# A change to a kernel

A Trainium2 kernel in Tile for eight cores. Each change is traced through the code before it is run; then its result is given, and at the end why.

## The inputs

From the reference program:

~~~python
kernel_name = 'mk_early_fusion_d1_tok_img512_r4_732556'
~~~

The reference program's inputs, by name, type and shape, before any split over the cores:

~~~text
x: bfloat16 [16, 2, 104, 104]
txt: bfloat16 [16, 512, 128]
L0_tok_gamma: bfloat16 [10, 104, 104]
L0_tok_beta: bfloat16 [10, 104, 104]
L0_tok_W: bfloat16 [128, 10, 8, 8]
L0_tok_b: bfloat16 [128]
L0_attn_log_decay: bfloat16 [128]
L0_attn_mix_w: bfloat16 [128, 128]
L0_attn_mix_b: bfloat16 [128]
L0_ffn_Wg: bfloat16 [128, 8]
L0_ffn_Wgu: bfloat16 [8, 128, 512]
L0_ffn_bgu: bfloat16 [8, 512]
L0_ffn_Wd: bfloat16 [8, 256, 128]
L0_ffn_bd: bfloat16 [8, 128]
~~~

## The kernel

This version passes the check below. Parts that the changes do not touch are left out, as marked.

~~~python
from concourse import bass, mybir
F32 = mybir.dt.float32
BF16 = mybir.dt.bfloat16
ACTF = mybir.ActivationFunctionType
ALU = mybir.AluOpType
AX = mybir.AxisListType
NE = 8
GROUPS = [list(range(8))]
def input_shard_spec():
    ax = ("core_a", "core_b", "hbm")
    return {"x": (ax, None, None, None), "txt": (ax, None, None)}
def kernel(tc, ins, outs):
    nc = tc.nc
    x, txt = ins["x"], ins["txt"]
    gamma, beta = ins["L0_tok_gamma"], ins["L0_tok_beta"]
    W, tok_b = ins["L0_tok_W"], ins["L0_tok_b"]
    ld, mixw, mixb = ins["L0_attn_log_decay"], ins["L0_attn_mix_w"], ins["L0_attn_mix_b"]
    Wg, Wgu, bgu = ins["L0_ffn_Wg"], ins["L0_ffn_Wgu"], ins["L0_ffn_bgu"]
    Wd, bd = ins["L0_ffn_Wd"], ins["L0_ffn_bd"]
    out = outs[0]
    with (
        tc.sbuf_pool(name="const", bufs=1) as cp,
        tc.sbuf_pool(name="work", bufs=2) as wp,
        tc.psum_pool(name="ps", bufs=2) as pp,
        tc.tile_pool(name="dram", bufs=1, space=bass.MemoryType.DRAM) as dp,
    ):
        XS = cp.tile([104, 3, 4, 112], BF16, name="XS")
        GB = cp.tile([104, 2, 10, 104], BF16, name="GB")
        Wn = cp.tile([128, 10, 8, 8], BF16, name="Wn")
        TX = cp.tile([128, 2, 4, 128], BF16, name="TX")
        ldb = cp.tile([128, 128], BF16, name="ldb")
        cols = cp.tile([128, 3], BF16, name="cols")
        mwn = cp.tile([128, 128], BF16, name="mwn")
        wg_n = cp.tile([128, NE], BF16, name="wg_n")
        wgr = cp.tile([128, NE, 512], BF16, name="wgr")
# ... lines 36 to 49 stand in the diff
                                fill=0.0, base=0, channel_multiplier=1)
        xh_ = x[:].rearrange("b c h w -> h (b c) w")
        dma = [
# ... lines 53 to 69 stand in the diff
            (nc.sync, bdp[0:NE], bd[:, :]),
        ]
        EN = mybir.EngineType
        order = tc.manual_schedule(engines={EN.SP, EN.Activation, EN.PE, EN.DVE, EN.Pool})
        order.__enter__()
        for eng, dst, src in dma:
            eng.dma_start(out=dst, in_=src)
        def warm(n):
            wt = pp.tile([128, 512], F32, tag="acc", bufs=1, name="warm")
            for k in range(n):
                nc.tensor.matmul(wt[:, 0:256], lhsT=ones_b[:, 0:128], rhs=ones_b[:, 0:256], start=True, stop=True)
        warm(17)
        mh = cp.tile([128, 4], F32, name="mh")
        nc.gpsimd.memset(mh[:], -0.5)
        Aw = cp.tile([104, 2, 128], BF16, name="Aw")
        nc.gpsimd.memset(Aw[:, 1], -2.0)
        nc.gpsimd.affine_select(out=Aw[:, 1], in_=Aw[:, 1], pattern=[[0, 128]], compare_op=ALU.is_ge, fill=-1.0,
                                base=-4, channel_multiplier=1)
        nc.gpsimd.affine_select(out=Aw[:, 1], in_=Aw[:, 1], pattern=[[0, 128]], compare_op=ALU.is_ge, fill=-1.0,
                                base=99, channel_multiplier=-1)
        idf = cp.tile([128, 128], F32, name="idf")
        nc.vector.tensor_copy(out=idf[:], in_=idb[:])
        nc.vector.tensor_scalar(out=Aw[:, 0], in0=Aw[:, 1], scalar1=-2.0, scalar2=1.0, op0=ALU.mult, op1=ALU.add)
        nt = cp.tile([128, 6], F32, name="nt")
        nc.gpsimd.iota(nt[:, 0:4], pattern=[[-1, 4]], base=-169, channel_multiplier=-4,
                       allow_small_or_imprecise_dtypes=True)
        nc.gpsimd.iota(nt[:, 4:6], pattern=[[-128, 2]], base=0, channel_multiplier=-1,
                       allow_small_or_imprecise_dtypes=True)
        spb = cp.tile([128, 128], F32, name="spb")
        spc = cp.tile([128, 1], F32, name="spc")
        ps = cp.tile([128, 6, 128], BF16, name="ps")
        pt = cp.tile([128, 681], F32, name="pt")
        it = cp.tile([128, 512 + 169], F32, name="it")
        XG = cp.tile([104, 4, 13, 10, 8], BF16, name="XG")
        XT = cp.tile([80, 4, 13, 104], BF16, name="XT")
        SQ = cp.tile([104, 4, 104], BF16, name="SQ")
        st = cp.tile([128, 2, 2], F32, name="st")
        sm = cp.tile([128, 8], F32, name="sm")
        Wp = cp.tile([128, 8, 10, 8], BF16, name="Wp")
        WT = cp.tile([80, 8, 128], BF16, name="WT")
        colf = cp.tile([128, 3], F32, name="colf")
        cG = cp.tile([128, 169], F32, name="cG")
        cB = cp.tile([128, 169], F32, name="cB")
        hT = cp.tile([128, 384], F32, name="hT")
# ... lines 114 to 119 stand in the diff
                                  in_=GB[:, k].rearrange("p c (t w) -> p c t w", w=8))
        SH = [(0, 4), (1, 0), (1, 8), (2, 0), (2, 8)]
        def patch_mult(b, s_):
            rb, o = SH[s_]
            nc.vector.tensor_tensor(
# ... lines 125 to 134 stand in the diff
                r.append((k, lo, hi, pxt))
            return r
        def patch_out(eng, k, lo, hi, pxt):
            if eng is nc.scalar:
                nc.scalar.activation(out=XT[:, k, lo:hi], in_=pxt[0:80, 0:hi - lo], func=ACTF.Copy)
            else:
                eng.tensor_copy(out=XT[:, k, lo:hi], in_=pxt[0:80, 0:hi - lo])
        def stat_mm(src):
            pst = pp.tile([128, 4, 104], F32, tag="m", name="pst")
            nc.tensor.matmul(pst[:], lhsT=Aw[:, 0], rhs=src, start=True, stop=False, skip_group_check=True)
            nc.tensor.matmul(pst[:, :, 0:4], lhsT=Aw[:, 1], rhs=src[:, :, 0:4], start=False, stop=False,
                             skip_group_check=True)
            nc.tensor.matmul(pst[:, :, 100:104], lhsT=Aw[:, 1], rhs=src[:, :, 100:104], start=False, stop=True,
                             skip_group_check=True)
            return pst
        def stat_sum(k, pst):
            nc.vector.tensor_reduce(out=st[:, k], in_=pst[:].rearrange("p (b c) w -> p b (c w)", b=2), axis=AX.X,
                                    op=ALU.add)
        NPIX = 10.0 * 104 * 104
        def stat_fin():
            nc.vector.tensor_scalar(out=sm[:, 0:2], in0=st[:, 0], scalar1=1.0 / NPIX, scalar2=None, op0=ALU.mult)
            nc.vector.tensor_tensor(out=sm[:, 6:8], in0=sm[:, 0:2], in1=sm[:, 0:2], op=ALU.mult)
            nc.vector.tensor_scalar(out=sm[:, 2:4], in0=st[:, 1], scalar1=1.0 / NPIX, scalar2=1e-7, op0=ALU.mult,
                                    op1=ALU.add)
            nc.vector.tensor_tensor(out=sm[:, 2:4], in0=sm[:, 2:4], in1=sm[:, 6:8], op=ALU.subtract)
            nc.gpsimd.tensor_tensor(out=sm[:, 4:6], in0=sm[:, 2:4], in1=mh[:, 0:2], op=ALU.pow)
        def conv(dst, k, n):
            for q in range(8):
                nc.tensor.matmul(dst.rearrange("p b (y t) -> p b y t", t=13), lhsT=WT[:, q],
                                 rhs=XT[:, k:k + n].rearrange("p b t (y h) -> p b y t h", h=8)[:, :, :, :, q],
                                 start=q == 0, stop=q == 7)
        def ln_tiles(key):
            return (wp.tile([128, 4, 6], F32, tag="bs", name="bs" + key),
                    wp.tile([128, 4, 2], F32, tag="mv", bufs=3, name="mv" + key),
                    wp.tile([128, 4], F32, tag="ve", name="ve" + key),
                    wp.tile([128, 4], F32, tag="rs", bufs=3, name="rs" + key))
        def ln_stats(src, ln, lo, hi):
            bs, mv, ve, rs = ln
            for i in range(lo, hi):
                nc.vector.bn_stats(out=bs[:, i], in_=src[:, i])
            for i in range(lo, hi):
                nc.vector.bn_aggr(out=mv[:, i], in_=bs[:, i])
            nc.vector.tensor_scalar(out=ve[:, lo:hi], in0=mv[:, lo:hi, 1], scalar1=1e-5, scalar2=None, op0=ALU.add)
            nc.gpsimd.tensor_tensor(out=rs[:, lo:hi], in0=ve[:, lo:hi], in1=mh[:, lo:hi], op=ALU.pow)
        def neg_mean(eng, ln, lo, hi, key):
            nm = wp.tile([128, 4], F32, tag="nm", name="nm" + key)
            if eng is nc.vector:
                eng.scalar_tensor_tensor(out=nm[:, lo:hi], in0=ln[1][:, lo:hi, 0], scalar=-1.0, in1=ln[3][:, lo:hi],
                                         op0=ALU.mult, op1=ALU.mult)
            else:
                eng.tensor_tensor(out=nm[:, lo:hi], in0=ln[1][:, lo:hi, 0], in1=ln[3][:, lo:hi], op=ALU.mult)
                eng.tensor_scalar(out=nm[:, lo:hi], in0=nm[:, lo:hi], scalar1=-1.0, scalar2=None, op0=ALU.mult)
            return nm
        def apply_act(dst, src, ln, nm, lo, hi):
            for i in range(lo, hi):
                nc.scalar.activation(out=dst(i), in_=src(i), func=ACTF.Identity, scale=ln[3][:, i:i + 1],
                                     bias=nm[:, i:i + 1])
# ... lines 192 to 203 stand in the diff
            nc.tensor.transpose(out=ph[:, 1], in_=hP[:, b], identity=idf[:])
            return ph
        def image_center(b, ph, ln):
            xh = wp.tile([128, 2, 128], F32, tag="xh", name="xhI")
            for i in range(2):
                nc.vector.scalar_tensor_tensor(out=xh[:, i], in0=ph[:, i], scalar=ln[1][:, i, 0:1], in1=ps[:, 4 + i],
                                               op0=ALU.subtract, op1=ALU.mult)
            return xh
        def image_u(b, xh, ln):
            for i in range(2):
                nc.vector.tensor_scalar(out=uI[b][:, i], in0=xh[:, i], scalar1=ln[3][:, i:i + 1], scalar2=None,
                                        op0=ALU.mult)
        def image_carry(b):
            pca = pp.tile([128, 1], F32, tag="m", name="pca")
            for i in range(2):
                nc.tensor.matmul(pca[:], lhsT=uI[b][:, i], rhs=ones_b[:, 0:1], start=i == 0, stop=i == 1)
            return pca
        def text_tr(b, tag, n):
            ptt = pp.tile([128, 512], BF16, tag=tag, bufs=n, name="ptt")
            for j in range(4):
                nc.tensor.transpose(out=ptt[:, j * 128:(j + 1) * 128], in_=TX[:, b, j], identity=idb[:])
            return ptt
        def text_cum(b, tag, n):
            pc = pp.tile([128, 512], F32, tag=tag, bufs=n, name=f"pcT{b}")
            for j in range(4):
                nc.tensor.matmul(pc[:], lhsT=uT[b][:, j], rhs=trit[:, j].rearrange("p a b -> p (a b)"), start=j == 0,
                                 stop=j == 3)
# ... lines 231 to 241 stand in the diff
            def __init__(self, key, tiles, N, hterm):
                self.key, self.tiles, self.N, self.hterm, self.n = key, tiles, N, hterm, len(tiles)
                n = self.n
                self.y = cp.tile([128, n * 128], BF16, name="y" + key)
                self.x2 = cp.tile([128, 4, 128], BF16, name="x2" + key)
                self.cb = cp.tile([128, 4, 128], BF16, name="cb" + key)
                self.h2 = cp.tile([128, 4, 128], F32, name="h2" + key)
                self.xb = cp.tile([128, N], BF16, name="xb" + key)
                self.cT = cp.tile([128, N], BF16, name="cT" + key)
                self.bc = cp.tile([128, NE, N], BF16, name="bc" + key)
                self.cD = dp.tile([NE, N], BF16, name="cD" + key)
                self.o = cp.tile([128, n, 128], BF16, name="o" + key)
                self.ln = None
            def init(self):
                nc.gpsimd.memset(self.x2[:, :, 0:1], 1.0)
                nc.gpsimd.memset(self.cb[:], 0.0)
            def mix_h(self, tag, nb):
                self.pm = pp.tile([128, 4, 128], F32, tag=tag, bufs=nb, name="pm" + self.key)
                self.pl = pp.tile([128, 4, NE], F32, tag=tag, bufs=nb, name="pl" + self.key)
                for dst, rb, rf in ((self.pm, idb[:], idf[:]), (self.pl, wg_n[:], wgf[:])):
                    for i in range(self.n):
                        lh, r = self.hterm(i, rb, rf)
                        nc.tensor.matmul(dst[:, i], lhsT=lh, rhs=r, start=i == 0, stop=False, skip_group_check=True)
                        nc.tensor.matmul(dst[:, i], lhsT=MBC[:], rhs=rb, start=False, stop=False,
                                         skip_group_check=True)
            def mix_y(self, lo, hi):
                for i in range(lo, hi):
                    nc.tensor.matmul(self.pm[:, i], lhsT=self.y[:, i * 128:(i + 1) * 128], rhs=mwT[:], start=False,
                                     stop=i == self.n - 1, skip_group_check=True)
            def gate_y(self):
                for i in range(self.n):
                    for r in (Mh, Ml):
                        nc.tensor.matmul(self.pl[:, i], lhsT=self.y[:, i * 128:(i + 1) * 128], rhs=r[:], start=False,
                                         stop=i == self.n - 1 and r is Ml, skip_group_check=True)
            def stats(self, lo, hi):
                if self.ln is None:
                    self.ln = ln_tiles("2" + self.key)
                ln_stats(self.pm, self.ln, lo, hi)
            def norm_dve(self, lo, hi):
                for i in range(lo, hi):
                    nc.vector.tensor_scalar(out=self.x2[:, i, 1:128], in0=self.pm[:, i, 1:128],
                                            scalar1=self.ln[1][:, i, 0:1], scalar2=self.ln[3][:, i:i + 1],
                                            op0=ALU.subtract, op1=ALU.mult)
            def norm_act(self, nm, lo, hi):
                apply_act(lambda i: self.x2[:, i, 1:128], lambda i: self.pm[:, i, 1:128], self.ln, nm, lo, hi)
            def gate1(self, eng):
                n, B = self.n, [128, self.n, NE]
                lg, mx, hs, dl, mk = (wp.tile([128, 4, w], F32, tag=t, name=t + self.key)[:, 0:n]
                                      for t, w in (("lg", NE), ("mx", 8), ("hs", 1), ("dl", NE), ("mk", NE)))
                self.g = lg, mx, hs, dl, mk
                eng.tensor_tensor(out=mk, in0=self.ln[1][:, 0:n, 0:1].to_broadcast(B),
                                  in1=sWg[:].rearrange("p (o c) -> p o c", o=1).to_broadcast(B), op=ALU.mult)
# ... lines 294 to 296 left out
            def gate2(self, eng):
                n, B = self.n, [128, self.n, NE]
                lg, mx, hs, dl, mk = self.g
                eng.tensor_tensor(out=hs, in0=mx[:, :, 0:1], in1=mx[:, :, 1:2], op=ALU.add)
                eng.tensor_scalar(out=hs, in0=hs, scalar1=0.5, scalar2=None, op0=ALU.mult)
                eng.tensor_tensor(out=dl, in0=lg, in1=hs.to_broadcast(B), op=ALU.subtract)
                eng.tensor_tensor(out=dl, in0=dl,
                                  in1=self.ln[3][:, 0:n].rearrange("p (a o) -> p a o", o=1).to_broadcast(B),
                                  op=ALU.mult)
                nc.scalar.activation(out=dl, in_=dl, func=ACTF.Tanh)
                nc.vector.tensor_tensor(out=mk, in0=lg, in1=mx[:, :, 1:2].to_broadcast(B), op=ALU.is_ge)
            def gate3(self, eng):
                lg, mx, hs, dl, mk = self.g
                eng.tensor_scalar(out=dl, in0=dl, scalar1=0.5, scalar2=0.5, op0=ALU.mult, op1=ALU.add)
                eng.tensor_tensor(out=self.cb[:, 0:self.n, 0:NE], in0=dl, in1=mk, op=ALU.mult)
            def tr(self, src, tag, nb):
                p = pp.tile([128, 512], BF16, tag=tag, bufs=nb, name="px" + self.key)
                for i, (o, m) in enumerate(self.tiles):
                    nc.tensor.transpose(out=p[:, o:o + m], in_=src[0:m, i], identity=idb[0:m, 0:m])
                return p
            def xb_out(self, p):
                nc.scalar.activation(out=self.xb[:], in_=p[:, 0:self.N], func=ACTF.Copy)
            def h2_out(self):
                nc.scalar.activation(out=self.h2[:, 0:self.n], in_=self.pm[:, 0:self.n], func=ACTF.Copy)
            def cT_out(self, p):
                nc.vector.tensor_copy(out=self.cT[:], in_=p[:, 0:self.N])
            def bounce(self, lo):
                nc.sync.dma_start(out=self.cD[:], in_=self.cT[0:NE, :])
                for e in range(lo, NE, 2):
                    nc.sync.dma_start(out=self.bc[:, e:e + 2], in_=self.cD[e:e + 2, :].partition_broadcast(128))
# ... lines 327 to 332 stand in the diff
        pst1 = stat_mm(SQ[:])
        patch_mult(0, 0)
# ... lines 335 to 405 stand in the diff
        Mh = cp.tile([128, NE], BF16, name="Mh")
# ... lines 407 to 457 stand in the diff
        GT[0].norm_act(nm2, 2, 4)
        GT[0].gate2(nc.vector)
        sel = cp.tile([128, 4, 128], BF16, name="sel")
        nc.gpsimd.tensor_copy(out=sel[:], in_=idb[:, 0:4].rearrange("p (e o) -> p e o", o=1).to_broadcast([128, 4, 128]))
        pf = [fold_mm(e) for e in (4, 5)]
# ... lines 463 to 473 stand in the diff
            g = pp.tile([128, 512], F32, tag="g", name="g" + G.key)
            nc.tensor.matmul(g[:, 0:G.N], lhsT=wgu[:, e, c * 128:c * 128 + 128], rhs=G.xb[:], start=True, stop=True)
            s = wp.tile([128, 512], BF16, tag="s", bufs=3, name="s" + G.key)
# ... lines 477 to 487 stand in the diff
                    nc.scalar.activation(out=pbs[:, 0:G.N], in_=pb[:, 0:G.N], func=ACTF.Copy)
                    nc.gpsimd.tensor_tensor(out=xc[:, 0:G.N], in0=pbs[:, 0:G.N], in1=G.xb[:], op=ALU.mult)
            else:
                nc.gpsimd.tensor_tensor(out=xc[:, 0:G.N], in0=G.bc[:, e], in1=G.xb[:], op=ALU.mult)
            xcs[G.key, e] = xc
        def u_mm(k):
            G, e, c = units[k]
            u = pp.tile([128, 512], F32, tag="u", bufs=3, name="u" + G.key)
            nc.tensor.matmul(u[:, 0:G.N], lhsT=wgu[:, e, 256 + c * 128:384 + c * 128], rhs=xcs[G.key, e][:, 0:G.N],
                             start=True, stop=True)
            h = wp.tile([128, 512], BF16, tag="h", bufs=4, name="h" + G.key)
            nc.vector.tensor_tensor(out=h[:, 0:G.N], in0=u[:, 0:G.N], in1=gs.pop(k)[:, 0:G.N], op=ALU.mult)
            hs_[k] = h
        def d_mm(k):
            G, e, c = units[k]
            if e == 0 and c == 0:
                G.acc = pp.tile([128, 4, 128], F32, tag="acc", bufs=1, name="acc" + G.key)
                for i, (o, m) in enumerate(G.tiles):
                    nc.tensor.matmul(G.acc[0:m, i], lhsT=G.cT[:, o:o + m], rhs=bdp[:], start=i == 0, stop=False,
                                     skip_group_check=True)
            h = hs_.pop(k)
            last = e == NE - 1 and c == 1
            for i, (o, m) in enumerate(G.tiles):
                nc.tensor.matmul(G.acc[0:m, i], lhsT=h[:, o:o + m], rhs=wd[:, e, c], start=False,
                                 stop=last and i == G.n - 1, skip_group_check=True)
            if last:
# ... lines 514 to 520 stand in the diff
        def gather(dst, src):
            with tc.collective(replica_groups=GROUPS, shared_outs=[dst[:]], sems=1) as cc:
                (recv,) = cc.sems
                cc.remote_dma_broadcast_einops(dst[:], src, remote_sem=recv, repeat="R p f -> S p R f")
                cc.wait_inc(recv, 16, acquire=[dst[:]])
        def send_text(b):
            gather(aT[b], GT[b].o[:].rearrange("p i c -> p (i c)"))
            nc.sync.dma_start(
                out=out[:].rearrange("(r b) t c -> b r t c", b=2)[b, :, 169:681].rearrange("r (p j) c -> p r (j c)", j=4),
                in_=aT[b][:])
        def send_image():
            gather(aI, GI.o[:].rearrange("p i c -> p (i c)"))
            for (b, t0, t1, i, p0, p1) in ((0, 0, 128, 0, 0, 128), (0, 128, 169, 1, 0, 41), (1, 0, 87, 1, 41, 128),
                                           (1, 87, 169, 2, 0, 82)):
                nc.sync.dma_start(out=ov[b, t0:t1], in_=aI[p0:p1, :, i * 128:(i + 1) * 128])
        GT[0].send = lambda: send_text(0)
        GT[1].send = lambda: send_text(1)
        GI.send = send_image
        S = {}
# ... lines 540 to 571 stand in the diff
                                           op0=ALU.add, op1=ALU.mult)
        def pre_6(G):
            G.mix_h("m", 2)
# ... lines 575 to 598 stand in the diff
                                        compare_op=ALU.is_ge, fill=0.0, base=-128 * i, channel_multiplier=-1)
            nc.gpsimd.memset(GI.y[:, 338:384], 0.0)
            GI.init()
        def i_1():
            S["pc"] = pp.tile([128, 2, 169], F32, tag="m", name="pcI")
            for b in range(2):
                for i in range(2):
                    nc.tensor.matmul(S["pc"][:, b], lhsT=uI[b][:, i], rhs=tri[:, i], start=b == 0 and i == 0,
                                     stop=b == 1 and i == 1, skip_group_check=True)
# ... lines 608 to 641 stand in the diff
~~~

## The check

Each version is built for the chip and then run in the instruction-level simulator with its race detector on. The run must end, and the outputs must be finite and agree with the reference within bounds. A version can fail by a data race, a semaphore race, a deadlock, NaN or inf, wrong values, a read of memory that it has not written, or a refusal by the build. The simulator fills memory that was never written with NaN and refuses most reads of bytes that still belong to an earlier tile. Tile gives a tile its slot at its first write; tiles of one tag take their slots in the order in which the code first writes them, while other ready work may be reordered; a deadlock over slots is found when the kernel is built.

## Change 1, to the kernel above

~~~diff
--- before.py
+++ after.py
@@ -36,14 +36,12 @@
         wgu = cp.tile([128, NE, 512], BF16, name="wgu")
         wd = cp.tile([128, NE, 2, 128], BF16, name="wd")
         bdp = cp.tile([128, 128], BF16, name="bdp")
-        bgp = cp.tile([128, 512], BF16, name="bgp")
         nc.vector.memset(XS[96:104, 1], 0.0)
         nc.vector.memset(XS[0:4, 2], 0.0)
         nc.gpsimd.memset(XS[:, :, :, 0:4], 0.0)
         nc.gpsimd.memset(XS[:, :, :, 108:112], 0.0)
         ones_b = cp.tile([128, 512], BF16, name="ones_b")
         nc.vector.memset(ones_b[:], 1.0)
-        nc.gpsimd.memset(bgp[:], 0.0)
         nc.gpsimd.memset(bdp[:], 0.0)
         idb = cp.tile([128, 128], BF16, name="idb")
         nc.gpsimd.affine_select(out=idb[:], in_=ones_b[:, 0:128], pattern=[[-1, 128]], compare_op=ALU.is_equal,
@@ -53,17 +51,16 @@
             (nc.scalar, GB[:, 0], gamma[:].rearrange("c h w -> h c w")),
             (nc.sync, XS[:, 0, :, 4:108], xh_),
             (nc.sync, ldb[:], ld[:].partition_broadcast(128)),
+            (nc.sync, cols[:, 0:1], ld[:].rearrange("(p o) -> p o", o=1)),
             (nc.scalar, GB[:, 1], beta[:].rearrange("c h w -> h c w")),
             (nc.sync, XS[0:100, 1, :, 4:108], xh_[4:104]),
             (nc.sync, XS[4:104, 2, :, 4:108], xh_[0:100]),
             (nc.sync, Wn[:].rearrange("e c h w -> e (c h w)"), W[:].rearrange("e c h w -> e (c h w)")),
             (nc.sync, TX[:], txt[:].rearrange("b (p j) c -> p b j c", j=4)),
-            (nc.sync, cols[:, 0:1], ld[:].rearrange("(p o) -> p o", o=1)),
             (nc.sync, cols[:, 1:2], tok_b[:].rearrange("(p o) -> p o", o=1)),
             (nc.sync, cols[:, 2:3], mixb[:].rearrange("(p o) -> p o", o=1)),
             (nc.sync, mwn[:], mixw[:, :]),
             (nc.sync, wg_n[:], Wg[:, :]),
-            (nc.sync, bgp[0:NE], bgu[:, :]),
             (nc.sync, wgr[:, 0:4], Wgu[0:4].rearrange("e d h -> d e h")),
             (nc.sync, wgr[:, 4:8], Wgu[4:8].rearrange("e d h -> d e h")),
             (nc.sync, wd[:], Wd[:].rearrange("e (c h) d -> h e c d", c=2)),
@@ -114,6 +111,7 @@
         hP = cp.tile([128, 2, 128], F32, name="hP")
         cc_ = cp.tile([128, 2, 169], F32, name="cc_")
         carry = cp.tile([128, 2], F32, name="carry")
+        dum = cp.tile([128, 1], F32, name="dum")
         X0 = XS[:, 0, :, 4:108]
         def patch_copy(k):
             nc.gpsimd.tensor_copy(out=XG[:, 2 + k].rearrange("p t c w -> p c t w"),
@@ -125,10 +123,10 @@
                 out=XG[:, b, :, 2 * s_:2 * s_ + 2].rearrange("p t c w -> p c t w"),
                 in0=XS[:, rb, 2 * b:2 * b + 2, o:o + 104].rearrange("p c (t w) -> p c t w", w=8),
                 in1=GB[:, 0, 2 * s_:2 * s_ + 2].rearrange("p c (t w) -> p c t w", w=8), op=ALU.mult)
-        def patch_tr(k):
+        def patch_tr(k, tags):
             r = []
-            for lo, hi in ((0, 7), (7, 13)):
-                pxt = pp.tile([128, 7, 104], BF16, tag="u", bufs=3, name="pxt")
+            for (lo, hi), (tag, nb) in zip(((0, 7), (7, 13)), tags):
+                pxt = pp.tile([128, 7, 104], BF16, tag=tag, bufs=nb, name="pxt")
                 for t in range(lo, hi):
                     nc.tensor.transpose(out=pxt[0:80, t - lo], in_=XG[:, k, t].rearrange("p c w -> p (c w)"),
                                         identity=idb[0:104, 0:104])
@@ -192,12 +190,14 @@
         uI = [cp.tile([128, 2, 128], BF16, name=f"uI{b}") for b in range(2)]
         uT = [cp.tile([128, 4, 128], BF16, name=f"uT{b}") for b in range(2)]
         TT = cp.tile([128, 2, 512], BF16, name="TT")
-        def image_h(b, pxc):
+        def image_c(b):
             nc.vector.scalar_tensor_tensor(out=cc_[:, b], in0=cG[:], scalar=sm[:, 6 + b:7 + b], in1=cB[:],
                                            op0=ALU.mult, op1=ALU.add)
+        def image_h(b, pxc):
             nc.vector.scalar_tensor_tensor(out=hT[:, b * 169:(b + 1) * 169], in0=pxc[:, 0],
                                            scalar=sm[:, 4 + b:5 + b], in1=cc_[:, b], op0=ALU.mult, op1=ALU.add)
-            nc.scalar.activation(out=hP[:, b, 0:41], in_=hT[:, b * 169 + 128:b * 169 + 169], func=ACTF.Copy)
+            nc.vector.scalar_tensor_tensor(out=hP[:, b, 0:41], in0=pxc[:, 0, 128:169], scalar=sm[:, 4 + b:5 + b],
+                                           in1=cc_[:, b, 128:169], op0=ALU.mult, op1=ALU.add)
         def image_tr(b):
             ph = pp.tile([128, 2, 128], F32, tag="m", name="ph")
             nc.tensor.transpose(out=ph[:, 0], in_=hT[:, b * 169:b * 169 + 128], identity=idf[:])
@@ -231,11 +231,12 @@
             return pc
         def fold_mm(e):
             pf = pp.tile([128, 512], F32, tag="u", bufs=3, name="pf")
-            nc.tensor.matmul(pf[:], lhsT=fold[:], rhs=wgr[:, e], start=True, stop=False)
-            nc.tensor.matmul(pf[:], lhsT=se0[:, e], rhs=bgp[:], start=False, stop=True)
+            nc.tensor.matmul(pf[:], lhsT=fold[:], rhs=wgr[:, e], start=True, stop=True)
             return pf
         def fold_out(e, pf):
             nc.scalar.activation(out=wgu[:, e], in_=pf[:], func=ACTF.Copy)
+            if e % 4 == 3:
+                nc.sync.dma_start(out=wgu[0:1, e - 3:e + 1], in_=bgu[e - 3:e + 1].rearrange("(o e) h -> o e h", o=1))
         TIL = [(128 * j, 128) for j in range(4)]
         TII = [(0, 128), (128, 128), (256, 82)]
         class Group:
@@ -327,6 +328,7 @@
         GT = [Group(f"T{b}", TIL, 512, lambda i, rb, rf, b=b: (TT[:, b, i * 128:(i + 1) * 128], rb))
               for b in range(2)]
         GI = Group("I", TII, 338, lambda i, rb, rf: (hT[:, i * 128:(i + 1) * 128], rf))
+        U, GG, MM, AC = ("u", 3), ("g", 2), ("m", 2), ("acc", 1)
         patch_copy(0)
         nc.vector.tensor_tensor(out=SQ[:], in0=X0, in1=X0, op=ALU.mult)
         pst0 = stat_mm(X0)
@@ -335,71 +337,77 @@
         patch_mult(1, 0)
         stat_sum(0, pst0)
         nc.scalar.activation(out=spb[:], in_=ldb[:], func=ACTF.Softplus, scale=-1.0)
+        nc.scalar.activation(out=spc[:], in_=cols[:, 0:1], func=ACTF.Softplus, scale=-1.0)
+        nc.scalar.activation(out=dum[:], in_=mh[:, 0:1], func=ACTF.Exp)
         warm(2)
-        tg = patch_tr(2)
-        nc.gpsimd.iota(it[:, 512:681], pattern=[[1, 169]], base=-680, channel_multiplier=0,
-                       allow_small_or_imprecise_dtypes=True)
+        tg = patch_tr(2, (U, U))
+        nc.gpsimd.memset(hP[:], 0.0)
+        nc.gpsimd.memset(hT[:, 338:384], 0.0)
         patch_copy(1)
-        for s_ in (1, 2):
-            patch_mult(0, s_)
-        for s_ in (3, 4):
+        for s_ in range(1, 5):
             patch_mult(0, s_)
         patch_out(nc.scalar, *tg[0])
         patch_out(nc.scalar, *tg[1])
-        warm(4)
-        tb = patch_tr(3)
-        ti = patch_tr(0)
-        patch_out(nc.scalar, *tb[0])
-        patch_out(nc.vector, *tb[1])
+        warm(2)
+        tb = patch_tr(3, (U, AC))
+        ti = patch_tr(0, (GG, GG))
         stat_sum(1, pst1)
         nc.gpsimd.tensor_copy(out=Wp[:], in_=Wn[:].rearrange("e c h w -> e h c w"))
         patch_out(nc.vector, *ti[0])
-        patch_out(nc.scalar, *ti[1])
-        nc.scalar.activation(out=spc[:], in_=cols[:, 0:1], func=ACTF.Softplus, scale=-1.0)
+        patch_out(nc.scalar, *tb[0])
+        patch_out(nc.scalar, *tb[1])
+        pw = pp.tile([128, 8, 128], BF16, tag="m", name="pw")
+        for k in range(8):
+            nc.tensor.transpose(out=pw[0:80, k], in_=Wp[:, k].rearrange("e c w -> e (c w)"), identity=idb[:])
+        patch_out(nc.vector, *ti[1])
+        nc.vector.tensor_copy(out=WT[:], in_=pw[0:80])
         stat_fin()
-        pw = []
-        for q in range(2):
-            pw.append(pp.tile([128, 4, 128], BF16, tag="g", name="pw"))
-            for k in range(4):
-                nc.tensor.transpose(out=pw[q][0:80, k], in_=Wp[:, q * 4 + k].rearrange("e c w -> e (c w)"),
-                                    identity=idb[:])
-        for q in range(2):
-            nc.vector.tensor_copy(out=WT[:, q * 4:q * 4 + 4], in_=pw[q][0:80])
-        nc.vector.scalar_tensor_tensor(out=sm[:, 6:8], in0=sm[:, 0:2], scalar=-1.0, in1=sm[:, 4:6], op0=ALU.mult,
-                                       op1=ALU.mult)
-        nc.gpsimd.iota(it[:, 0:512], pattern=[[1, 4], [4, 128]], base=-511, channel_multiplier=0,
-                       allow_small_or_imprecise_dtypes=True)
-        nc.vector.tensor_copy(out=colf[:], in_=cols[:])
         pgb = pp.tile([128, 2, 169], F32, tag="g", name="pgb")
         conv(pgb[:], 2, 2)
         pxc0 = pp.tile([128, 1, 169], F32, tag="g", name="pxc")
         conv(pxc0[:], 0, 1)
-        for i in (4, 5, 0, 1):
-            nc.scalar.activation(out=ps[:, i], in_=spb[:], func=ACTF.Exp, scale=nt[:, i:i + 1])
-        lnT0 = ln_tiles("T0")
-        ln_stats(TX[:, 0], lnT0, 0, 4)
-        nc.gpsimd.memset(hP[:], 0.0)
-        nc.gpsimd.memset(hT[:, 338:384], 0.0)
-        nc.scalar.activation(out=cG[:], in_=pgb[:, 0], func=ACTF.Copy)
-        nc.scalar.activation(out=cB[:], in_=pgb[:, 1], func=ACTF.Identity, bias=colf[:, 1:2])
+        nc.vector.tensor_copy(out=colf[:], in_=cols[:])
         trit = cp.tile([128, 4, 4, 128], BF16, name="trit")
-        for j in range(4):
+        def text_mask(j):
             nc.gpsimd.affine_select(out=trit[:, j].rearrange("p a b -> p (a b)"), in_=ones_b[:],
                                     pattern=[[1, 4], [4, 128]], compare_op=ALU.is_ge, fill=0.0, base=-j,
                                     channel_multiplier=-4)
-        ptt = text_tr(0, "u", 3)
+        lnT0 = ln_tiles("T0")
+        ln_stats(TX[:, 0], lnT0, 0, 4)
+        nc.gpsimd.iota(it[:, 0:512], pattern=[[1, 4], [4, 128]], base=-511, channel_multiplier=0,
+                       allow_small_or_imprecise_dtypes=True)
+        nc.gpsimd.iota(it[:, 512:681], pattern=[[1, 169]], base=-680, channel_multiplier=0,
+                       allow_small_or_imprecise_dtypes=True)
+        nc.vector.scalar_tensor_tensor(out=sm[:, 6:8], in0=sm[:, 0:2], scalar=-1.0, in1=sm[:, 4:6], op0=ALU.mult,
+                                       op1=ALU.mult)
+        for i in (4, 5):
+            nc.scalar.activation(out=ps[:, i], in_=spb[:], func=ACTF.Exp, scale=nt[:, i:i + 1])
+        nc.scalar.activation(out=cG[:], in_=pgb[:, 0], func=ACTF.Copy)
+        nc.scalar.activation(out=cB[:], in_=pgb[:, 1], func=ACTF.Identity, bias=colf[:, 1:2])
+        for i in (0, 1):
+            nc.scalar.activation(out=ps[:, i], in_=spb[:], func=ACTF.Exp, scale=nt[:, i:i + 1])
+        ptt = text_tr(0, "m", 2)
         for s_ in range(1, 5):
             patch_mult(1, s_)
+        image_c(0)
         image_h(0, pxc0)
+        nmT0 = neg_mean(nc.vector, lnT0, 0, 4, "T0")
+        xhb = [wp.tile([128, 4, 128], BF16, tag="xhb", name=f"xhT{b}") for b in range(2)]
+        apply_act(lambda i: xhb[0][:, i], lambda i: TX[:, 0, i], lnT0, nmT0, 0, 2)
         for i in (2, 3):
             nc.scalar.activation(out=ps[:, i], in_=spb[:], func=ACTF.Exp, scale=nt[:, i:i + 1])
-        nmT0 = neg_mean(nc.vector, lnT0, 0, 4, "T0")
-        xhb = wp.tile([128, 4, 128], BF16, tag="xhb", name="xhT0")
-        apply_act(lambda i: xhb[:, i], lambda i: TX[:, 0, i], lnT0, nmT0, 0, 4)
+        apply_act(lambda i: xhb[0][:, i], lambda i: TX[:, 0, i], lnT0, nmT0, 2, 4)
+        t1i = patch_tr(1, (U, U))
+        warm(2)
         ph0 = image_tr(0)
-        t1i = patch_tr(1)
+        text_mask(0)
+        lnT1 = ln_tiles("T1")
+        for i in (0, 1):
+            nc.vector.bn_stats(out=lnT1[0][:, i], in_=TX[:, 1, i])
         lnI0 = ln_tiles("I0")
         ln_stats(ph0, lnI0, 0, 2)
+        for j in (1, 2, 3):
+            text_mask(j)
         xI0 = image_center(0, ph0, lnI0)
         mwT = cp.tile([128, 128], BF16, name="mwT")
         MBC = cp.tile([128, 128], BF16, name="MBC")
@@ -407,51 +415,51 @@
         Ml = cp.tile([128, NE], BF16, name="Ml")
         sWg = cp.tile([128, NE], F32, name="sWg")
         wgf = cp.tile([128, NE], F32, name="wgf")
-        nc.gpsimd.tensor_copy(out=MBC[:], in_=cols[:, 2:3].to_broadcast([128, 128]))
-        nc.gpsimd.tensor_copy(out=wgf[:], in_=wg_n[:])
-        pmw = pp.tile([128, 128], BF16, tag="m", name="pmw")
+        pmw = pp.tile([128, 128], BF16, tag="g", name="pmw")
         nc.tensor.transpose(out=pmw[:], in_=mwn[:], identity=idb[:])
-        nc.vector.tensor_copy(out=mwT[:], in_=pmw[:])
-        pM = pp.tile([128, 2, NE], F32, tag="m", name="pM")
+        pM = pp.tile([128, 2, NE], F32, tag="g", name="pM")
         nc.tensor.matmul(pM[:, 0], lhsT=mwn[:], rhs=wg_n[:], start=True, stop=True)
         nc.tensor.matmul(pM[:, 1], lhsT=ones_b[:, 0:128], rhs=wg_n[:], start=True, stop=True)
-        nc.vector.tensor_tensor(out=uT[0][:], in0=xhb[:], in1=ps[:, 0:4], op=ALU.mult)
+        warm(4)
+        nc.vector.tensor_tensor(out=uT[0][:, 0:2], in0=xhb[0][:, 0:2], in1=ps[:, 0:2], op=ALU.mult)
+        nc.vector.tensor_copy(out=mwT[:], in_=pmw[:])
+        nc.vector.tensor_copy(out=Mh[:], in_=pM[:, 0])
+        nc.vector.tensor_tensor(out=uT[0][:, 2:4], in0=xhb[0][:, 2:4], in1=ps[:, 2:4], op=ALU.mult)
         image_u(0, xI0, lnI0)
-        nc.vector.tensor_copy(out=Mh[:], in_=pM[:, 0])
         nc.vector.tensor_tensor(out=Ml[:], in0=pM[:, 0], in1=Mh[:], op=ALU.subtract)
         nc.vector.tensor_copy(out=sWg[:], in_=pM[:, 1])
         nc.scalar.activation(out=TT[:, 0], in_=ptt[:], func=ACTF.Copy)
         nc.scalar.activation(out=pt[:, 0:512], in_=it[:, 0:512], func=ACTF.Exp, scale=spc[:])
+        nc.gpsimd.tensor_copy(out=MBC[:], in_=cols[:, 2:3].to_broadcast([128, 128]))
+        nc.gpsimd.tensor_copy(out=wgf[:], in_=wg_n[:])
         GT[0].init()
         fold = cp.tile([128, 128], BF16, name="fold")
         nc.gpsimd.tensor_copy(out=fold[:], in_=idb[:])
         nc.gpsimd.memset(fold[0:1, :], -1.0)
         nc.gpsimd.memset(fold[:, 0:1], 0.0)
-        se0 = cp.tile([128, NE, 128], BF16, name="se0")
-        nc.gpsimd.memset(se0[:], 0.0)
-        nc.gpsimd.tensor_copy(out=se0[:, :, 0:1], in_=idb[:, 0:NE].rearrange("p (e o) -> p e o", o=1))
         pc0 = text_cum(0, "g", 2)
         pca0 = image_carry(0)
         nc.vector.tensor_copy(out=carry[:, 0:1], in_=pca0[:])
-        patch_out(nc.scalar, *t1i[0])
         GT[0].mix_h("m", 2)
         for h in (0, 256):
             nc.vector.scalar_tensor_tensor(out=GT[0].y[:, h:h + 256], in0=pc0[:, h:h + 256], scalar=carry[:, 0:1],
                                            in1=pt[:, h:h + 256], op0=ALU.add, op1=ALU.mult)
-        pf = [fold_mm(e) for e in (0, 1)]
+        patch_out(nc.scalar, *t1i[0])
+        patch_out(nc.scalar, *t1i[1])
+        nc.scalar.activation(out=pt[:, 512:681], in_=it[:, 512:681], func=ACTF.Exp, scale=spc[:])
+        nc.scalar.activation(out=dum[:], in_=mh[:, 0:1], func=ACTF.Silu)
+        pf = [fold_mm(0)]
         GT[0].mix_y(0, 2)
         GT[0].mix_y(2, 4)
         GT[0].gate_y()
-        patch_out(nc.scalar, *t1i[1])
-        for e in (0, 1):
-            fold_out(e, pf[e])
+        fold_out(0, pf[0])
         GT[0].stats(0, 2)
         GT[0].stats(2, 4)
         pxc1 = pp.tile([128, 1, 169], F32, tag="g", name="pxc")
         conv(pxc1[:], 1, 1)
-        pf = [fold_mm(e) for e in (2, 3)]
-        for e in (2, 3):
-            fold_out(e, pf[e - 2])
+        pf = [fold_mm(e) for e in (1, 2, 3)]
+        for e in (1, 2, 3):
+            fold_out(e, pf[e - 1])
         GT[0].gate1(nc.vector)
         GT[0].norm_dve(0, 2)
         nm2 = neg_mean(nc.vector, GT[0].ln, 0, 4, "2T0")
@@ -463,11 +471,12 @@
         px = GT[0].tr(GT[0].x2, "u", 3)
         GT[0].xb_out(px)
         GT[0].gate3(nc.vector)
+        image_c(1)
         image_h(1, pxc1)
-        for e in (4, 5):
-            fold_out(e, pf[e - 4])
+        for i in (2, 3):
+            nc.vector.bn_stats(out=lnT1[0][:, i], in_=TX[:, 1, i])
         units = [(G, e, c) for G in (GT[0], GT[1], GI) for e in range(NE) for c in range(2)]
-        NSEL = {"T0": 4, "T1": 0, "I": 0}
+        NSEL = {"T0": 4, "T1": 2, "I": 2}
         gs, hs_, xcs, pbs = {}, {}, {}, {}
         def g_mm(k):
             G, e, c = units[k]
@@ -477,11 +486,11 @@
             nc.scalar.activation(out=s[:, 0:G.N], in_=g[:, 0:G.N], func=ACTF.Silu)
             gs[k] = s
         def xc_make(G, e):
-            xc = wp.tile([128, 512], BF16, tag="xc", bufs=3, name="xc" + G.key)
+            xc = wp.tile([128, 512], BF16, tag="xc", bufs=4, name="xc" + G.key)
             if e < NSEL[G.key]:
                 pb = pp.tile([128, 512], F32, tag="m", name="pb" + G.key)
                 nc.tensor.matmul(pb[:, 0:G.N], lhsT=sel[:, e], rhs=G.cT[:], start=True, stop=True)
-                if e == 0:
+                if G.key == "T0" and e < 2:
                     nc.vector.tensor_tensor(out=xc[:, 0:G.N], in0=pb[:, 0:G.N], in1=G.xb[:], op=ALU.mult)
                 else:
                     pbs = wp.tile([128, 512], BF16, tag="pbs", name="pbs" + G.key)
@@ -514,7 +523,6 @@
                 for lo, hi, m in ((0, 4, 128),) if G.n == 4 else ((0, 2, 128), (2, 3, 82)):
                     nc.vector.tensor_tensor(out=G.o[0:m, lo:hi], in0=G.acc[0:m, lo:hi], in1=G.h2[0:m, lo:hi],
                                             op=ALU.add)
-                G.send()
         aI = cp.tile([128, 8, 384], BF16, name="aI")
         aT = [cp.tile([128, 8, 512], BF16, name=f"aT{b}") for b in range(2)]
         ov = out[:].rearrange("(r b) t c -> b t r c", b=2)
@@ -540,32 +548,30 @@
         def t1_0():
             nc.gpsimd.memset(GI.o[:], 0.0)
             GT[0].bounce(4)
-            GT[0].h2_out()
             S["ph"] = image_tr(1)
-            S["lnT"] = ln_tiles("T1")
-            S["pf"] = [fold_mm(6)]
-            fold_out(6, S["pf"][0])
+            for i in range(4):
+                nc.vector.bn_aggr(out=lnT1[1][:, i], in_=lnT1[0][:, i])
+            nc.vector.tensor_scalar(out=lnT1[2][:], in0=lnT1[1][:, :, 1], scalar1=1e-5, scalar2=None, op0=ALU.add)
+            nc.gpsimd.tensor_tensor(out=lnT1[3][:], in0=lnT1[2][:], in1=mh[:], op=ALU.pow)
+            for e in (4, 5):
+                fold_out(e, pf[e - 4])
         def t1_1():
             S["lnI"] = ln_tiles("I1")
             ln_stats(S["ph"], S["lnI"], 0, 2)
             S["xh"] = image_center(1, S["ph"], S["lnI"])
+            S["nm"] = neg_mean(nc.vector, lnT1, 0, 4, "T1")
+            GT[1].init()
         def t1_2():
-            ln_stats(TX[:, 1], S["lnT"], 0, 4)
+            apply_act(lambda i: xhb[1][:, i], lambda i: TX[:, 1, i], lnT1, S["nm"], 0, 2)
             image_u(1, S["xh"], S["lnI"])
-            S["pf"] = [fold_mm(7)]
-            fold_out(7, S["pf"][0])
-            GT[1].init()
+            S["ptt"] = text_tr(1, "m", 2)
+            nc.scalar.activation(out=TT[:, 1], in_=S["ptt"][:], func=ACTF.Copy)
+            GT[0].h2_out()
         def t1_3():
-            S["nm"] = neg_mean(nc.vector, S["lnT"], 0, 4, "T1")
+            apply_act(lambda i: xhb[1][:, i], lambda i: TX[:, 1, i], lnT1, S["nm"], 2, 4)
             S["pca"] = image_carry(1)
             nc.vector.tensor_copy(out=carry[:, 1:2], in_=S["pca"][:])
-            S["xhb"] = wp.tile([128, 4, 128], BF16, tag="xhb", name="xhT1")
-            apply_act(lambda i: S["xhb"][:, i], lambda i: TX[:, 1, i], S["lnT"], S["nm"], 0, 2)
-            S["ptt"] = text_tr(1, "m", 2)
-            nc.scalar.activation(out=TT[:, 1], in_=S["ptt"][:], func=ACTF.Copy)
-        def t1_4():
-            apply_act(lambda i: S["xhb"][:, i], lambda i: TX[:, 1, i], S["lnT"], S["nm"], 2, 4)
-            nc.vector.tensor_tensor(out=uT[1][:], in0=S["xhb"][:], in1=ps[:, 0:4], op=ALU.mult)
+            nc.vector.tensor_tensor(out=uT[1][:], in0=xhb[1][:], in1=ps[:, 0:4], op=ALU.mult)
         def t1_5():
             S["pc"] = text_cum(1, "m", 2)
             nc.vector.scalar_tensor_tensor(out=GT[1].y[:], in0=S["pc"][:], scalar=carry[:, 1:2], in1=pt[:, 0:512],
@@ -575,24 +581,27 @@
         def pre_7(G):
             G.mix_y(0, G.n)
             G.gate_y()
+        def pre_7b(G):
             G.stats(0, G.n)
         def pre_8(G):
+            S["nm"] = neg_mean(nc.gpsimd, G.ln, 0, G.n, "2" + G.key)
             G.gate1(nc.gpsimd)
-            S["nm"] = neg_mean(nc.gpsimd, G.ln, 0, G.n, "2" + G.key)
         def pre_9(G):
             G.gate2(nc.gpsimd)
             G.norm_act(S["nm"], 0, 2)
         def pre_10(G):
             G.norm_act(S["nm"], 2, G.n)
             G.gate3(nc.gpsimd)
+        def pre_10b(G):
             G.h2_out()
         def pre_11(G):
             S["px"] = G.tr(G.x2, "m", 2)
+            S["pcb"] = G.tr(G.cb, "m", 2)
+        def pre_12(G):
+            G.cT_out(S["pcb"])
             G.xb_out(S["px"])
-        def pre_12(G):
-            S["pcb"] = G.tr(G.cb, "m", 2)
-            G.cT_out(S["pcb"])
-            G.bounce(0)
+            G.bounce(2)
+        tri = cp.tile([128, 2, 169], BF16, name="tri")
         def i_0():
             for i in range(2):
                 nc.gpsimd.affine_select(out=tri[:, i], in_=ones_b[:, 0:169], pattern=[[1, 169]],
@@ -608,34 +617,41 @@
             nc.vector.tensor_tensor(
                 out=GI.y[:, 0:338].rearrange("p (b t) -> p b t", b=2), in0=S["pc"][:],
                 in1=pt[:, 512:681].rearrange("p (o t) -> p o t", o=1).to_broadcast([128, 2, 169]), op=ALU.mult)
-        tri = cp.tile([128, 2, 169], BF16, name="tri")
-        nc.scalar.activation(out=pt[:, 512:681], in_=it[:, 512:681], func=ACTF.Exp, scale=spc[:])
         def pre(G):
-            return [lambda f=f: f(G) for f in (pre_6, pre_7, pre_8, pre_9, pre_10, pre_11, pre_12)]
+            return [lambda f=f: f(G) for f in (pre_6, pre_7, pre_7b, pre_8, pre_9, pre_10, pre_10b, pre_11, pre_12)]
+        def f_last():
+            f = [fold_mm(e) for e in (6, 7)]
+            for e in (6, 7):
+                fold_out(e, f[e - 6])
         extra = {}
-        steps = [t1_0, t1_1, t1_2, t1_3, t1_4, t1_5] + pre(GT[1])
-        for k, f in enumerate(steps):
-            extra[k] = f
+        for k, f in enumerate([t1_0, t1_1, t1_2, t1_3, t1_5] + pre(GT[1])):
+            extra.setdefault(k, []).append(f)
+        extra[6].append(f_last)
         for k, f in enumerate([i_0, i_1] + pre(GI)):
-            extra[17 + k] = f
+            extra.setdefault(17 + k, []).append(f)
+        extra.setdefault(29, []).append(lambda: GT[0].send())
+        extra.setdefault(37, []).append(lambda: GT[1].send())
         g_mm(0)
         g_mm(1)
-        pcb = GT[0].tr(GT[0].cb, "m", 2)
+        pcb = GT[0].tr(GT[0].cb, "u", 3)
         GT[0].cT_out(pcb)
-        xc_make(GT[0], 0)
+        for e in range(3):
+            xc_make(GT[0], e)
         for k in range(len(units) + 2):
             if k < len(units):
                 G, e, c = units[k]
                 if k + 1 < len(units) and k:
                     g_mm(k + 1)
-                if c == 0:
-                    if e + 1 < NE:
-                        xc_make(G, e + 1)
-                    elif k + 2 < len(units):
-                        xc_make(units[k + 2][0], 0)
+                if c == 0 and (k or e == 0):
+                    if e + 2 < NE:
+                        if k:
+                            xc_make(G, e + 2)
+                    elif k + 4 < len(units):
+                        xc_make(units[k + 4][0], units[k + 4][1])
                 u_mm(k)
             if k >= 2:
                 d_mm(k - 2)
-            if k in extra:
-                extra[k]()
+            for f in extra.get(k, ()):
+                f()
+        GI.send()
         order.__exit__(None, None, None)
~~~

### Trace

1. The hunks in order.
 - `bgp` and its memset and load go. The `cols[:, 0:1]` load moves up, and a `dum` tile is added.
 - `patch_tr` takes tags. `image_h` is split into `image_c` and `image_h`, and `hP` is now written on the Vector engine from `pxc`.
 - `fold_mm` becomes one matmul. `fold_out` adds a DMA of `bgu` into row 0 of `wgu` at e = 3 and e = 7.
 - The head is reordered: one `pw` bank on tag m, `text_mask`, an early `lnT1`, both `xhb` tiles, and `pmw`/`pM` on tag g. `se0` is gone, and `fold_out` of 4 and 5 is deferred.
 - `NSEL` becomes 4, 2, 2, and `xc` gets 4 buffers.
 - The two text sends move into `extra`, and `GI.send()` comes after the driver loop. `t1_4` goes, `pre` grows from 7 to 9 stages, and the bounce starts at 2.
 - The driver loop makes `xc` two experts ahead instead of one.

2. Bias path. `fold[:, 0:1]` is 0, so row 0 of `pf` is 0, and the old `se0` matmul put `bgu[e]` there. Now `wgu[0:1, e - 3:e + 1]`, shape [1, 4, 512], receives `bgu[e-3:e+1]` viewed as [1, 4, 512]. Could a reader of experts 4 to 7 come before that DMA? `f_last` is in `extra[6]`, and unit 8 (e = 4) is issued by `g_mm(k + 1)` at k = 7, so the DMA is written first and Tile orders it after the four copies. Experts 0 to 3 are finished by `fold_out(3)`, ahead of `g_mm(0)`. `bgp` was BF16 and loaded by the same sync queue without a cast, so the dtypes agree.

3. PSUM slots in the head.
 - `tg` takes two u banks; `tb` takes the third u and acc (1456 B); `ti` takes both g banks.
 - `pw` is 8 × 128 × 2 = 2048 B, one bank, in the m slot of `pst0`, which `stat_sum(0, pst0)` has read.
 - `pgb` and `pxc0` follow `ti` on g, after both Vector `patch_out` calls.
 - `ptt` and `ph0` hold the two m banks. `pmw` and `pM` take g once `cG`, `cB` and `image_h(0, pxc0)` have read.
 - `mix_h` needs two m banks: `ptt` ends at the `TT[:, 0]` copy and `pca0` at the `carry` copy, both written earlier.

4. Tag u around the deferred copies. `pf` for 4 and 5 holds two of three u banks until `t1_0`. `px` takes the third and `xb_out` frees it; `pcb` takes it and `cT_out` frees it; then `u_mm(0)` takes it. One free bank at each step suffices with slots drawn from free ones, so no cycle forms here.

5. Tag m in the first loop trips. `GT[0].pm` stays until `h2_out` in `t1_2`, so one m bank serves the others. The three `pb` tiles before the loop are each read by the Vector or Scalar engine. `ph` in `t1_0` ends at `image_center` in `t1_1`. `pb` for e = 3 at k = 2 ends at its `pbs` copy, and `ptt` follows. Each reader stands before the next tile's first write.

6. `lnT1` is begun early: `bs` (2 buffers) is held from the first `bn_stats` to `t1_0`. I0 and 2T0 pass one after the other through the remaining slot, and `bn_aggr` reads all four columns after columns 2 and 3 are written just above `units`. `dum` is written twice from `mh` and never read. `hP` gets PSUM as its only PSUM tensor input, which is legal.

7. `xc` schedule, run by hand. Experts 0, 1, 2 of T0 are made before the loop. At k = 0 the inner `if k:` skips. At k = 2, e = 1 makes e = 3. At k = 10, e = 5 makes e = 7. At k = 12, e = 6: `e + 2 < NE` is 8 < 8, false, and `k + 4` is 16, so `xc_make(units[16][0], units[16][1])` is `xc_make(GT[1], 0)`. At k = 14 it makes (GT[1], 1). Four buffers hold the live tiles. Are the operands of T1 ready at k = 12?

8. `extra` for T1 is numbered from the list: t1_0 0, t1_1 1, t1_2 2, t1_3 3, t1_5 4, then pre_6 5, pre_7 6, pre_7b 7, pre_8 8, pre_9 9, pre_10 10, pre_10b 11, pre_11 12, pre_12 13. The writers of `GT[1].cT` and `GT[1].xb` are `G.cT_out(S["pcb"])` and `G.xb_out(S["px"])`, both in `pre_12`, at the end of trip 13. The extras of trip 12 also run after that trip's `xc_make`.

9. So at k = 12, `e < NSEL["T1"]` is 0 < 2, and `nc.tensor.matmul(pb[:, 0:G.N], lhsT=sel[:, e], rhs=G.cT[:], ...)` reads `cTT1`. No earlier printed line writes that tile; `cp` gives it its own name, and GT[0] and GI have their own. The `pbs` multiply likewise reads `G.xb[:]` before its write. A dependency tracker orders accesses as traced, so it makes the later `cT_out` wait for this read, not the reverse. The old version had `pre_12` at trip 12 and made T1's first `xc` at k = 14, which was in order.

10. The image group by the same count: i_0 17, i_1 18, pre_6 19 through pre_12 27. `xc_make(GI, 0)` falls at k = 28, after `pre_12`. `bounce(2)` fills `bc` 2 to 7, and `xc_make(GT[1], 2)` at k = 16 follows trip 13. Only T1's expert 0 is early; expert 1 at k = 14 is after `pre_12`.

11. Sends: T0's last `d_mm` is unit 15 at k = 17, and its send at 29 follows; T1's last is at k = 33, and its send at 37 follows; `GI.send()` closes the loop. The body of lines 514 to 520 beyond the removed call shows nothing that conflicts.

12. Weighing. The read of `GT[1].cT` and `GT[1].xb` at k = 12 precedes their first write on every schedule, since trace order fixes it. It should surface as a read of a tile never written, at the build or in the simulator; NaN in the outputs would only be its consequence. No earlier fault was found.

Verdict before the run: it reads memory that it has not written, or goes out of bounds (chance of passing: 4 in 100).

### Result

The version read memory that it had not written, or went out of bounds.

~~~text
concourse.bass_interp.WorkerFailure: Worker process crashed during simulation: 1 (exit code 1), 2 (exit code 1), 3 (exit code 1), 4 (exit code 1), 5 (exit code 1), 6 (exit code 1), 7 (exit code 1), 8 (exit code 1)
Worker 1 raised RuntimeError: Attempt to read data for sbuf tensor cTT1_218 (id: 62) accessed memory that's uninitialized
(The other workers' errors are in this exception's `raised`, and on stderr.)
~~~

## Trying a fix

Step 9 already finds this fault: `cTT1_218` in the message is the `cT` tile of `GT[1]`, read by the `pb` matmul made at k = 12, while `pre_12` writes it only at the end of trip 13. The suffix 218 and id 62 are the tool's labels.

~~~diff
--- before.py
+++ after.py
@@ -647,6 +647,7 @@
                         if k:
                             xc_make(G, e + 2)
-                    elif k + 4 < len(units):
-                        xc_make(units[k + 4][0], units[k + 4][1])
+                    elif e == NE - 1 and k + 2 < len(units):
+                        for n in range(2):
+                            xc_make(units[k + 2][0], n)
                 u_mm(k)
             if k >= 2:
~~~

Experts 0 and 1 of T1 are now made at k = 14 and of the image at k = 30, after `pre_12` in trips 13 and 27. Three of four `xc` buffers are live at k = 14, and `px` and `pcb` have freed both m banks for the two `pb` tiles. The main risk is a later fault that the crash hid, in the collectives or in left-out lines. Chance of passing: 86 in 100.

The patched version passed the check.

The run confirms that the reordered calls pass; the patched version was not run on a chip. The patch cures the fault. It gives up part of the two-expert lead: expert 0 of T1 is made one expert ahead. The image's expert 0 also moves, from k = 28 to 30, although `pre_12` at 27 already preceded it. Packing T1's stages so that `pre_12` falls by trip 11 would be another place to mend.

## Why change 1 failed

The code's trace order decides: where the read is traced before the only write, the later write is made to wait for the read, and no schedule brings the value forward. Before the change, T1's first `xc_make` came at k = 14, after `pre_12` in trip 12, and with `NSEL["T1"]` at 0 it read `G.bc` and `G.xb`, not `G.cT`. A chip would very likely be harmed (not run): the matmul would multiply whatever bytes stand in that SBUF, giving a wrong T1 expert 0.

The trace in hindsight. Steps 7 to 9 decided it: the first T1 `xc_make` at k = 12 against `pre_12` at 13. The fault surfaced in simulation, which step 12 had left open as "at the build or in the simulator". Recounted: in the failing version T0's inner calls fall at k = 2, 4, 6, 8, 10 for e = 3 to 7, then T1 at 12 and 14; GI's first call is at 28, after its `pre_12` at 27. Lines 514 to 520, on which step 11 leaned, are all printed in the diff. The passing run of the patched version reports no deadlock from the PSUM slot orders of steps 3 to 5.

To carry over. When a software-pipelined loop is made to prefetch further ahead, or its producing stages are renumbered, count the trip of the first prefetch of each new group against the trip that writes its operands, including whether that write comes at the trip's end.
